# Staging of gather indices on the Pool engine in the first edge pass: copy granularity and its semaphore count

A Trainium2 kernel in raw Bass, reviewed for correctness before it was run.

## The reference

~~~python
import numpy as np
import jax
import jax.numpy as jnp
def _softmax(x, axis=-1):
    return jax.nn.softmax(x, axis=axis)
def _gelu(x):
    return jax.nn.gelu(x, approximate=True)
def _silu(x):
    return jax.nn.silu(x)
def _sigmoid(x):
    return jax.nn.sigmoid(x)
def _layernorm(x, axis=-1, eps=1e-05):
    m = jnp.mean(x, axis=axis, keepdims=True)
    v = jnp.var(x, axis=axis, keepdims=True)
    return (x - m) / jnp.sqrt(v + eps)
def _scatter_add(tgt, idx, src, axis=0):
    return tgt.at[idx].add(src)
def _segment_sum(src, seg, n):
    return jax.ops.segment_sum(src, seg, n)
kernel_name = 'mk_gnn_resnorm_d2_gnn_r8_5201cb'
def setup_inputs(seed: int=0):
    np.random.seed(seed)
    _w = jnp.asarray
    def _rec_inputs():
        import jax
        import jax.numpy as jnp
        _gk = jax.random.key(seed)
        x = -0.0009044 + 1 * jax.random.normal(jax.random.fold_in(_gk, 1), (12500, 32), jnp.float32)
        src = jax.random.randint(jax.random.fold_in(_gk, 2), (200000,), 0, 12500, jnp.int32)
        dst = jnp.minimum((12500 * jax.random.uniform(jax.random.fold_in(_gk, 3), (200000,)) ** 2.0).astype(jnp.int32), 99999)
        _o = jnp.argsort(dst, stable=True)
        src = src[_o]
        dst = dst[_o]
        edge_attr_10 = jax.random.uniform(jax.random.fold_in(_gk, 12), (200000, 10), jnp.float32, 0.0, 1)
        edge_attr_3 = 0.00109039 + 0.999626 * jax.random.normal(jax.random.fold_in(_gk, 13), (200000, 3), jnp.float32)
        edge_weight = jax.random.uniform(jax.random.fold_in(_gk, 14), (200000,), jnp.float32, 0.0, 0.999997)
        return (x, src, dst, edge_attr_10, edge_attr_3, edge_weight)
    x, src, dst, edge_attr_10, edge_attr_3, edge_weight = _rec_inputs()
    def _L0_gnn_setup():
        import jax, jax.numpy as jnp
        import numpy as np
        MUL = 16
        MOUT = 8
        TANH_GAIN = 1.593
        INV_SQRT3 = 0.5773502691896258
        PW_S = 0.17677669529663687
        PW_V = 0.25
        def _w3j_121():
            s2, s6 = (2 ** 0.5, 6 ** 0.5)
            M = np.zeros((5, 3, 3))
            M[0, 0, 1] = M[0, 1, 0] = 1 / s2
            M[1, 1, 2] = M[1, 2, 1] = 1 / s2
            M[2] = np.diag([-1.0, -1.0, 2.0]) / s6
            M[3, 0, 2] = M[3, 2, 0] = 1 / s2
            M[4] = np.diag([1.0, -1.0, 0.0]) / s2
            return jnp.asarray(np.transpose(M, (1, 0, 2)) / 5 ** 0.5, jnp.float32)
        W3J121 = _w3j_121()
        def _sph(edge_vec):
            n = edge_vec / jnp.linalg.norm(edge_vec, axis=1, keepdims=True)
            x, y, z = (n[:, 0], n[:, 1], n[:, 2])
            y1 = 3.0 ** 0.5 * n
            s15 = 15.0 ** 0.5
            y2 = jnp.stack([s15 * x * y, s15 * y * z, 5.0 ** 0.5 / 2 * (3 * z * z - 1), s15 * x * z, s15 / 2 * (x * x - y * y)], axis=1)
            return (y1, y2)
        def _forward(x, edge_src, edge_dst, edge_vec, emb, norm, W1, W2):
            N, E = (x.shape[0], edge_src.shape[0])
            xs = jnp.concatenate([x[edge_src, :8], x[edge_dst, :8]], axis=1)
            xv = jnp.concatenate([x[edge_src, 8:].reshape(E, 8, 3), x[edge_dst, 8:].reshape(E, 8, 3)], axis=1)
            y1, y2 = _sph(edge_vec)
            h = 2.0 ** 0.5 * jax.nn.relu(emb @ W1 / 10.0 ** 0.5)
            w = (h @ W2 / 16.0 ** 0.5).reshape(E, 7, MUL, MOUT)
            wa_s, wb_s, wa_g, wb_g, wc, wd, we = [w[:, i] for i in range(7)]
            s_out = PW_S * (jnp.einsum('eu,euw->ew', xs, wa_s) + INV_SQRT3 * jnp.einsum('eui,ei,euw->ew', xv, y1, wb_s))
            g_out = PW_S * (jnp.einsum('eu,euw->ew', xs, wa_g) + INV_SQRT3 * jnp.einsum('eui,ei,euw->ew', xv, y1, wb_g))
            v_out = PW_V * (INV_SQRT3 * jnp.einsum('eu,ek,euw->ewk', xs, y1, wc) + INV_SQRT3 * jnp.einsum('eui,euw->ewi', xv, wd) + jnp.einsum('eui,ea,iak,euw->ewk', xv, y2, W3J121, we))
            s_act = TANH_GAIN * jnp.tanh(s_out)
            gates = TANH_GAIN * jnp.tanh(g_out)
            edge_ftr = jnp.concatenate([s_act, (gates[:, :, None] * v_out).reshape(E, 24)], axis=1) * norm[:, None]
            return jax.ops.segment_sum(edge_ftr, edge_dst, num_segments=N)
        key = jax.random.key(seed)
        ks = jax.random.split(key, 8)
        N, E = (6250, 37500)
        return {'x': jax.random.normal(ks[0], (N, 32), jnp.float32), 'edge_src': jax.random.randint(ks[1], (E,), 0, N), 'edge_dst': jax.random.randint(ks[2], (E,), 0, N), 'edge_vec': jax.random.normal(ks[3], (E, 3), jnp.float32), 'emb': jax.random.uniform(ks[4], (E, 10), jnp.float32), 'norm': jax.random.uniform(ks[5], (E,), jnp.float32), 'W1': jax.random.normal(ks[6], (10, 16), jnp.float32), 'W2': jax.random.normal(ks[7], (16, 896), jnp.float32)}
    _L0_gnn_all = _L0_gnn_setup()
    _L0_gnn_in = {k: v for k, v in _L0_gnn_all.items() if k in ('W1', 'W2')}
    del _L0_gnn_all
    def _L1_gnn_setup():
        import jax, jax.numpy as jnp
        import numpy as np
        N_NODES = 12500
        N_EDGES = 200000
        DIM1 = 32
        LEAKY_SLOPE = 0.01
        key = jax.random.key(seed)
        k1, k2, k3, k4 = jax.random.split(key, 4)
        h = jax.random.normal(k1, (N_NODES, DIM1), dtype=jnp.float32)
        attn_w = jax.random.normal(k2, (2 * DIM1,), dtype=jnp.float32) * (1.0 / np.sqrt(2 * DIM1))
        src = jax.random.randint(k3, (N_EDGES,), 0, N_NODES, dtype=jnp.int32)
        dst = jax.random.randint(k4, (N_EDGES,), 0, N_NODES, dtype=jnp.int32)
        return {'h': h, 'attn_w': attn_w, 'src': src, 'dst': dst}
    _L1_gnn_all = _L1_gnn_setup()
    _L1_gnn_in = {k: v for k, v in _L1_gnn_all.items() if k in ('attn_w',)}
    del _L1_gnn_all
    return {'x': x, 'src': src, 'dst': dst, 'edge_attr_10': edge_attr_10, 'edge_attr_3': edge_attr_3, 'edge_weight': edge_weight, 'L0_gnn_W1': _L0_gnn_in['W1'], 'L0_gnn_W2': _L0_gnn_in['W2'], 'L1_gnn_attn_w': _L1_gnn_in['attn_w']}
def reference(x, src, dst, edge_attr_10, edge_attr_3, edge_weight, L0_gnn_W1, L0_gnn_W2, L1_gnn_attn_w):
    import jax
    import jax.numpy as jnp
    def _L0_gnn_ref(x, edge_src, edge_dst, edge_vec, emb, norm, W1, W2):
        import jax, jax.numpy as jnp
        import numpy as np
        MUL = 16
        MOUT = 8
        TANH_GAIN = 1.593
        INV_SQRT3 = 0.5773502691896258
        PW_S = 0.17677669529663687
        PW_V = 0.25
        def _w3j_121():
            s2, s6 = (2 ** 0.5, 6 ** 0.5)
            M = np.zeros((5, 3, 3))
            M[0, 0, 1] = M[0, 1, 0] = 1 / s2
            M[1, 1, 2] = M[1, 2, 1] = 1 / s2
            M[2] = np.diag([-1.0, -1.0, 2.0]) / s6
            M[3, 0, 2] = M[3, 2, 0] = 1 / s2
            M[4] = np.diag([1.0, -1.0, 0.0]) / s2
            return jnp.asarray(np.transpose(M, (1, 0, 2)) / 5 ** 0.5, jnp.float32)
        W3J121 = _w3j_121()
        def _sph(edge_vec):
            n = edge_vec / jnp.linalg.norm(edge_vec, axis=1, keepdims=True)
            x, y, z = (n[:, 0], n[:, 1], n[:, 2])
            y1 = 3.0 ** 0.5 * n
            s15 = 15.0 ** 0.5
            y2 = jnp.stack([s15 * x * y, s15 * y * z, 5.0 ** 0.5 / 2 * (3 * z * z - 1), s15 * x * z, s15 / 2 * (x * x - y * y)], axis=1)
            return (y1, y2)
        def _forward(x, edge_src, edge_dst, edge_vec, emb, norm, W1, W2):
            N, E = (x.shape[0], edge_src.shape[0])
            xs = jnp.concatenate([x[edge_src, :8], x[edge_dst, :8]], axis=1)
            xv = jnp.concatenate([x[edge_src, 8:].reshape(E, 8, 3), x[edge_dst, 8:].reshape(E, 8, 3)], axis=1)
            y1, y2 = _sph(edge_vec)
            h = 2.0 ** 0.5 * jax.nn.relu(emb @ W1 / 10.0 ** 0.5)
            w = (h @ W2 / 16.0 ** 0.5).reshape(E, 7, MUL, MOUT)
            wa_s, wb_s, wa_g, wb_g, wc, wd, we = [w[:, i] for i in range(7)]
            s_out = PW_S * (jnp.einsum('eu,euw->ew', xs, wa_s) + INV_SQRT3 * jnp.einsum('eui,ei,euw->ew', xv, y1, wb_s))
            g_out = PW_S * (jnp.einsum('eu,euw->ew', xs, wa_g) + INV_SQRT3 * jnp.einsum('eui,ei,euw->ew', xv, y1, wb_g))
            v_out = PW_V * (INV_SQRT3 * jnp.einsum('eu,ek,euw->ewk', xs, y1, wc) + INV_SQRT3 * jnp.einsum('eui,euw->ewi', xv, wd) + jnp.einsum('eui,ea,iak,euw->ewk', xv, y2, W3J121, we))
            s_act = TANH_GAIN * jnp.tanh(s_out)
            gates = TANH_GAIN * jnp.tanh(g_out)
            edge_ftr = jnp.concatenate([s_act, (gates[:, :, None] * v_out).reshape(E, 24)], axis=1) * norm[:, None]
            return jax.ops.segment_sum(edge_ftr, edge_dst, num_segments=N)
        return _forward(x, edge_src, edge_dst, edge_vec, emb, norm, W1, W2)
    def _L1_gnn_ref(h, attn_w, src, dst):
        import jax, jax.numpy as jnp
        import numpy as np
        N_NODES = 12500
        N_EDGES = 200000
        DIM1 = 32
        LEAKY_SLOPE = 0.01
        N, d = h.shape
        s_src = h @ attn_w[:d]
        s_dst = h @ attn_w[d:]
        e = s_src[src] + s_dst[dst]
        e = jnp.where(e >= 0, e, LEAKY_SLOPE * e)
        m = jax.ops.segment_max(e, dst, num_segments=N)
        ex = jnp.exp(e - m[dst])
        denom = jax.ops.segment_sum(ex, dst, num_segments=N)
        alpha = ex / denom[dst]
        out = jax.ops.segment_sum(h[src] * alpha[:, None], dst, num_segments=N)
        return out
    x = _layernorm(x + _L0_gnn_ref(x, src, dst, edge_attr_3, edge_attr_10, edge_weight, L0_gnn_W1, L0_gnn_W2), axis=-1)
    x = _layernorm(x + _L1_gnn_ref(x, L1_gnn_attn_w, src, dst), axis=-1)
    return x
_drawn_inputs = setup_inputs
def setup_inputs(seed=0):
    import zlib
    import numpy as np
    out = dict(_drawn_inputs(seed))
    spreads = {}
    factors = {}
    for name, (base, spread) in spreads.items():
        noise = np.random.default_rng([zlib.crc32(name.encode()), seed]).standard_normal(out[name].shape)
        drawn = base * np.exp(spread * noise) if base else spread * noise
        out[name] = jnp.asarray(drawn.astype(out[name].dtype))
    for name, factor in factors.items():
        out[name] = (out[name] * factor).astype(out[name].dtype)
    return out
~~~

## The kernel before

This version passed the check below.

Parts that the change does not touch are left out, as marked.

~~~python
import concourse.bass as bass
from concourse import mybir
from contextlib import ExitStack
def gnn_resnorm_kernel(nc, x, src, dst, emb, vec, weight, W1, W2, attn, out):
    f32 = mybir.dt.float32
    f32r = mybir.dt.float32r
    i32 = mybir.dt.int32
    ALU = mybir.AluOpType
    ACT = mybir.ActivationFunctionType
    AX = mybir.AxisListType
    N, DIM = x.shape
    E = src.shape[0]
    NEMB, HID = W1.shape
    P = 125
    PG = 128
    PS = 112
    EP = E // P
    NP = N // P
    assert P * EP == E and P * NP == N
    C = 40
    PAIRS = EP // (2 * C)
    GT = 4
    GW = GT * P
    GC = C // GT
    G2 = 2 * GC
    PW = 2 * GT
    PC = C // PW
    RING = 2 * PC
    NPIECES = EP // PW
    MO = 8
    NO = 6
    NOUT = NO * MO
    KF = 32
    SD = 48
    EW = 2 * SD
    NT = 2
    SB = 400
    EARLY = 5
    NZ = 16
    ZW = E * DIM // (PG * NZ)
    assert ZW * PG * NZ == E * DIM and ZW == E // 64
    NSB = E // SB
    ZROW = E + 200
    PAD = 256
    R1 = DIM + 2
    BIG = 3.0e38
    EPS = 1e-5
    TG = 1.593
    PW_S, PW_V, INV3 = 0.17677669529663687, 0.25, 0.5773502691896258
    KS = PW_S / HID ** 0.5
    KV = PW_V / HID ** 0.5
    C121 = 1.5 ** 0.5
    XC = 10
    CG = C - XC
    NG4 = 4
    KL = 25
    XP = XC * P
    FU = 20
    GS = KL * (DIM + 1) + 1
    PE2 = P + 1
    MAGIC = 1.5 * 2.0 ** 23
    FAR = 2.0 ** 100
# ... lines 63 to 68 left out
    with ctx:
        def sb(name, shape, dt=f32):
            return ctx.enter_context(nc.sbuf_tensor(name, shape, dt))
        def sem(name):
            return ctx.enter_context(nc.semaphore(name))
        def dram(name, shape, dt=f32):
            return nc.dram_tensor(name, shape, dt, kind="Internal").ap()
# ... lines 76 to 109 left out
        G_ps = [ctx.enter_context(nc.psum_tensor(f"G_ps{i}", [128, 1024], f32)) for i in range(2)]
        T_ps = [ctx.enter_context(nc.psum_tensor(f"T_ps{i}", [128, 512], f32)) for i in range(2)]
        R_ps = ctx.enter_context(nc.psum_tensor("R_ps", [128, 512], f32))
        Y_ps = ctx.enter_context(nc.psum_tensor("Y_ps", [128, 512], f32))
        src_i = sb("src_i", [PG, EP], i32)
        idx = sb("idx", [PG, RING * PW], i32)
        edge = sb("edge", [PG, RING * PW * EW])
        edge_c = edge[:, :].rearrange("p (c f) -> p c f", f=EW)
        all_sems = {}
        def S(name):
            if name not in all_sems:
                all_sems[name] = sem(name)
            return all_sems[name]
        with ExitStack() as st:
            def sbt(name, shape, dt=f32):
                return st.enter_context(nc.sbuf_tensor(name, shape, dt))
# ... lines 126 to 136 left out
            NF = 8
            NJ = 4
            NPH = NP // 2
            SPP = EP // SB
# ... lines 141 to 163 left out
            NSEL = 2 * PAIRS * XC
            SELB = NSEL // 4
# ... lines 166 to 168 left out
            with nc.Block() as block:
                @block.sync
                def _(sp):
                    by_rows(sp, dst_i[:, :], edges(dst, 1), S("a_dst"))
                    sp.wait_ge(S("a_idxz"), 2)
                    by_rows(sp, src_i[0:P, :], edges(src, 1), S("a_src"))
                    sp.dma_start(prev_i[1:P, :], dst.rearrange("(p c) -> p c", c=EP)[0:P - 1, EP - 1:EP], allow_slow_non_contiguous=True).then_inc(S("a_prev"), 16)
                    sp.wait_ge(S("a_zero"), 1)
# ... lines 177 to 205 left out
                def _(pool):
                    nc.gpsimd.memset(src_i[:, :], 0).then_inc(S("a_idxz"), 1)
                    nc.gpsimd.memset(blk_i[:, :], 0).then_inc(S("a_rowz"), 1)
                    nc.gpsimd.memset(last_i[:, :], 0).then_inc(S("a_rowz"), 1)
# ... lines 210 to 238 left out
                    def early(i):
                        for c in range(i * PW, (i + 1) * PW):
                            nc.gpsimd.indirect_dma_start(out=edge_c[:, c, 8:8 + DIM], out_offset=None, in_=xp_d,
                                                         in_offset=bass.IndirectOffsetOnAxis(src_i[:, c:c + 1], 0)).then_inc(S(f"b_gx{i}"), 16)
                    for i in range(EARLY - 1):
                        early(i)
# ... lines 245 to 270 left out
                def _(dve):
# ... lines 272 to 276 left out
                    V = nc.vector
# ... lines 278 to 382 left out
                    dve.wait_ge(S("a_src"), 32)
                    step(V.tensor_copy(ssel[:, :].rearrange("p (h c) -> p h c", c=XC), src_i[0:P, :].rearrange("p (h c) -> p h c", c=C)[:, :, CG:C]))
                    step(V.tensor_scalar(psel[:, :], ssel[:, :], 0.01, -0.495, ALU.mult, ALU.add))
                    step(V.tensor_scalar(psel[:, :], psel[:, :], MAGIC, None, ALU.add))
# ... lines 387 to 424 left out
                    pe.wait_ge(S("a_w2d"), 1)
                    for o in range(3 * MO):
                        last = nc.tensor.transpose(G_ps[0][:, o * HID:(o + 1) * HID], w2d[:, o * 128:(o + 1) * 128], ident[0:HID, 0:HID])
                    last.then_inc(S("a_wt"), 1)
                    pe.wait_ge(S("a_link"), 1)
                    nc.tensor.transpose(Y_ps[0:P, 0:P], link[:, :], ident[0:P, 0:P]).then_inc(S("a_linkT"), 1)
                    pe.wait_ge(S("a_sel"), 2)
                    for a in range(2):
                        for b in range(4):
                            last = nc.tensor.transpose(T_ps[a][0:SELB, b * P:(b + 1) * P], (psel, ksel)[a][:, b * SELB:(b + 1) * SELB], ident[0:P, 0:P])
                        last.then_inc(S("a_selp"), 1)
        with ExitStack() as st:
            def sbt(name, shape, dt=f32):
                return st.enter_context(nc.sbuf_tensor(name, shape, dt))
            def two(name, w, dt=f32):
                return [sbt(f"{name}_{h}", [P, w], dt) for h in range(2)]
            C1 = C + 1
            HW = 6 * KF
            xv = two("xv", C * DIM)
            xt = sbt("xt", [P, DIM * C1])
            ds = two("ds", DIM * C1)
            em = two("em", C * NEMB)
            dr = two("dr", C * 3)
            kp = two("kp", 8 * C1)
            drp = two("drp", C * 3)
            kpp = two("kpp", 8 * C1)
            nmp = two("nmp", C)
            tmp = sbt("tmp", [P, PW * 2 * 24])
            HL = [sbt(f"HL{h}", [P, PW * HW], f32r) for h in range(2)]
            FT = [sbt(f"FT{k}", [128, NT * GW], f32r) for k in range(2)]
            hid = [sbt(f"hid{k}", [128, GW]) for k in range(2)]
            prod = [[sbt(f"prod{k}_{i}", [128, 2 * GW]) for i in range(3)] for k in range(2)]
            rt = [sbt(f"rt{k}", [96, GW]) for k in range(2)]
            O = two("O", C1 * DIM)
            Z = two("Z", C1 * DIM)
            zr = sbt("zr", [P, C * DIM])
            th = sbt("th", [P, PW * 16])
            pa = sbt("pa", [P, PW * 24])
            pb = sbt("pb", [P, PW * 24])
            pg = sbt("pg", [P, PW * MO])
            NPC = DIM // 8
            NG = EP // GT
            NCH = 2 * PAIRS
            def slot(s):
                return edge_c[0:P, s * PW:(s + 1) * PW, :]
            def tiles(s):
                return slot(s).rearrange("p c (d k f) -> p c k d f", d=2, k=3)
            def half(h):
                return edge_c[0:P, h * C:(h + 1) * C, :]
            HLv = [a[:, :].rearrange("p (c k l d f) -> p c k l d f", k=3, l=2, d=2, f=16) for a in HL]
            tv = tmp[:, :].rearrange("p (cd a u) -> p cd a u", a=3, u=8)
            pav = pa[:, :].rearrange("p (c w a) -> p c w a", w=MO, a=3)
            pbv = pb[:, :].rearrange("p (c w a) -> p c w a", w=MO, a=3)
            pgv = pg[:, :].rearrange("p (c w) -> p c w", w=MO)
            cols = lambda a: a[:, :].rearrange("p (f c) -> p c f", c=C1)
            def some(n):
                return not isinstance(n, int) or n > 0
            def later(n):
                return not isinstance(n, int) or n > 1
            with nc.Block() as block:
                @block.sync
                def _(sp):
                    def hold(s, n):
                        sp.wait_ge(s, n)
                        sp.sem_inc(S("go"), 1)
                    def load(ch, h):
                        if later(ch):
                            hold(S("b_al"), ch * PC - PC)
                            hold(S("b_em"), ch * 2 - 2)
                            hold(S("b_sp"), ch * NPC - NPC)
                            hold(S("b_fs"), ch * NPC - NPC)
                        by_rows(sp, xv[h][:, :], xd_d.rearrange("(p c) f -> p (c f)", c=EP)[:, bass.ds(ch * C * DIM, C * DIM)], S(f"b_ld{h}"))
                        by_rows(sp, em[h][:, :], emb.rearrange("(p c) f -> p (c f)", c=EP)[:, bass.ds(ch * C * NEMB, C * NEMB)], S(f"b_ld{h}"))
                        by_rows(sp, dr[h][:, :], dir_d.rearrange("(p c) f -> p (c f)", c=EP)[:, bass.ds(ch * C * 3, C * 3)], S(f"b_ld{h}"))
                        by_rows(sp, kp[h][:, :].rearrange("p (a c) -> p a c", c=C1)[:, :, 1:],
                                edges(keep_d, 1)[:, bass.ds(ch * C, C)].rearrange("p (a c) -> p a c", a=1).broadcast_to([P, 8, C]), S(f"b_ld{h}"))
                    def load_post(ch, h, t):
                        if later(ch):
                            hold(S(f"b_z{h}"), t * NPC)
                        by_rows(sp, drp[h][:, :], dir_d.rearrange("(p c) f -> p (c f)", c=EP)[:, bass.ds(ch * C * 3, C * 3)], S(f"b_lp{h}"))
                        by_rows(sp, kpp[h][:, :].rearrange("p (a c) -> p a c", c=C1)[:, :, 1:],
                                edges(keep_d, 1)[:, bass.ds(ch * C, C)].rearrange("p (a c) -> p a c", a=1).broadcast_to([P, 8, C]), S(f"b_lp{h}"))
                        by_rows(sp, nmp[h][:, :], edges(weight, 1)[:, bass.ds(ch * C, C)], S(f"b_lp{h}"))
                    def store(ch):
                        hold(S("b_zr"), ch * NPC + NPC)
                        by_rows(sp, y0_d[0:E, :].rearrange("(p c) f -> p (c f)", c=EP)[:, bass.ds(ch * C * DIM, C * DIM)], zr[:, :], S("b_st"))
                    def turn(t, first=False, last=False):
                        for h in range(2):
                            ch = t * 2 + h
                            if not last:
                                load(ch + 2, h)
                            if not (first and h == 0) and not (last and h == 1):
                                load_post(ch + 1, 1 - h, t + h)
                            if not (first and h == 0):
                                store(ch - 1)
                    for h in range(2):
                        load(h, h)
                        load_post(h, h, 0)
                    turn(0, first=True)
                    with sp.Fori(1, PAIRS - 1) as t:
                        turn(t)
                    turn(PAIRS - 1, last=True)
                    store(NCH - 1)
                    sp.wait_ge(S("b_st"), 32 * NCH)
                @block.gpsimd
                def _(pool):
                    def hold(s, n):
                        pool.wait_ge(s, n)
                        pool.sem_inc(S("go"), 1)
                    def pace(p, c):
                        if c == 0:
                            hold(S("b_lo"), p + 1)
                        if c == 2 and (not isinstance(p, int) or p > 2):
                            hold(S("b_gs"), p * 2 - 4)
                        if c == 4:
                            hold(S("b_al"), p + 2)
                        if c == 6 and some(p):
                            hold(S("b_mul"), p * 6 - 4)
                    def turn(t):
                        fixed = isinstance(t, int)
                        for s in range(RING):
                            p = t * RING + s
                            for c in range(PW):
                                pace(p, c)
                                i = s * PW + c
                                if c == 0 and not fixed:
                                    nc.gpsimd.tensor_copy(idx[:, i:i + PW], src_i[:, bass.ds((p + RING) * PW, PW)]).then_inc(S("b_ix"), 1)
                                    hold(S("b_ix"), p - RING + 1)
                                col = src_i[:, (p + RING) * PW + c:(p + RING) * PW + c + 1] if fixed else idx[:, i:i + 1]
                                nc.gpsimd.indirect_dma_start(out=edge_c[:, i, 8:8 + DIM], out_offset=None, in_=xp_d,
                                                             in_offset=bass.IndirectOffsetOnAxis(col, 0)).then_inc(S(f"b_gx{s}"), 16)
                    for i in range(EARLY * PW, RING * PW):
                        nc.gpsimd.indirect_dma_start(out=edge_c[:, i, 8:8 + DIM], out_offset=None, in_=xp_d,
                                                     in_offset=bass.IndirectOffsetOnAxis(src_i[:, i:i + 1], 0)).then_inc(S(f"b_gx{i // PW}"), 16)
                    turn(0)
                    with pool.Fori(1, PAIRS - 1) as t:
                        turn(t)
                @block.scalar
                def _(act):
                    A = nc.scalar
                    HSCALE = (2.0 / NEMB) ** 0.5
                    def spread(i, ch, h, t):
                        act.wait_ge(S(f"b_ld{h}"), t * 128 + 128)
                        if some(ch):
                            act.wait_ge(S("b_fs"), ch * NPC)
                        A.activation(cols(xt)[:, 1:, i * 8:(i + 1) * 8], xv[h][:, :].rearrange("p (c f) -> p c f", f=DIM)[:, :, i * 8:(i + 1) * 8], ACT.Copy).then_inc(S("b_sp"), 1)
                    def place_emb(ch, h, t):
                        act.wait_ge(S(f"b_ld{h}"), t * 128 + 128)
                        if later(ch):
                            act.wait_ge(S("b_lo"), ch * PC - PC)
                        ev = em[h][:, :].rearrange("p (c f) -> p c f", f=NEMB)
                        A.activation(half(h)[:, :, 40:48], ev[:, :, 0:8], ACT.Copy).then_inc(S("b_em"), 1)
                        A.activation(half(h)[:, :, SD + 40:SD + 32 + NEMB], ev[:, :, 8:NEMB], ACT.Copy).then_inc(S("b_em"), 1)
                    def place_dst(i, ch, h):
                        act.wait_ge(S("b_fs"), ch * NPC + i + 1)
                        if later(ch):
                            act.wait_ge(S("b_lo"), ch * PC - PC)
                        A.activation(half(h)[:, :, SD + 8 + i * 8:SD + 16 + i * 8], cols(ds[h])[:, 1:, i * 8:(i + 1) * 8], ACT.Copy).then_inc(S("b_dc"), 1)
                    def gather_sums(i, ch, h, t):
                        act.wait_ge(S(f"b_z{h}"), t * NPC + i + 1)
                        if some(ch):
                            act.wait_ge(S("b_st"), ch * 32)
                        A.activation(zr[:, :].rearrange("p (c f) -> p c f", f=DIM)[:, :, i * 8:(i + 1) * 8], cols(Z[h])[:, 1:, i * 8:(i + 1) * 8], ACT.Copy).then_inc(S("b_zr"), 1)
                    def high(p, s, ch):
                        act.wait_ge(S("b_al"), p + 1)
                        act.wait_ge(S("b_em"), ch * 2 + 2)
                        if later(p):
                            act.wait_ge(S("b_T"), p * 2 * NT - 2 * NT)
                        for d in range(2):
                            A.activation(HLv[s % 2][:, :, :, 0, d], tiles(s)[:, :, :, d], ACT.Copy).then_inc(S("b_hi"), 1)
                    def out_of_T(n, k, i):
                        act.wait_ge(S("b_T"), n * NT + i + 1)
                        if i == 0 and later(n):
                            act.wait_ge(S("b_G"), n * 3 - 3)
                        A.activation(FT[k][:, i * GW:(i + 1) * GW], T_ps[i][:, 0:GW], ACT.Copy).then_inc(S("b_FT"), 1)
                    def relu(n, k):
                        act.wait_ge(S("b_H"), n + 1)
                        if later(n):
                            act.wait_ge(S("b_mul"), n * 3 - 3)
                        A.activation(hid[k][:, :], T_ps[0][:, 0:GW], ACT.Relu, scale=HSCALE).then_inc(S("b_hid"), 1)
                    def out_of_R(n, k):
                        act.wait_ge(S("b_R"), n + 1)
                        if later(n):
                            act.wait_ge(S("b_Y"), n - 1)
                        A.activation(rt[k][:, :], R_ps[0:96, 0:GW], ACT.Copy).then_inc(S("b_rt"), 1)
                    def tanh(m):
                        act.wait_ge(S("b_Y"), m * 2 + 2)
                        if some(m):
                            act.wait_ge(S("b_gs"), m * 2)
                        A.activation(th[:, :].rearrange("p (c f) -> p c f", f=16),
                                     Y_ps[0:P, 0:PW * NOUT].rearrange("p (c f) -> p c f", f=NOUT)[:, :, 0:16], ACT.Tanh).then_inc(S("b_th"), 1)
                    def turn(t, first=False, last=False):
                        for g in range(G2):
                            n, k, gc, h = t * G2 + g, g % 2, g % GC, g // GC
                            ch = t * 2 + h
                            if k == 0 and not (last and g + 4 >= G2):
                                s = (g + 4) // 2
                                high(t * RING + s, s % RING, t * 2 + s // PC)
                            if k == 1 and not (first and g < 3):
                                tanh(t * RING + (g - 3) // 2)
                            if not (first and g == 0):
                                out_of_R(n - 1, 1 - k)
                            if not (last and h == 1):
                                if gc == 0:
                                    place_emb(ch + 1, 1 - h, t + h)
                                if gc in (3, 4):
                                    place_dst(2 * gc - 6, ch + 1, 1 - h)
                                    place_dst(2 * gc - 5, ch + 1, 1 - h)
                            if not last and gc in (6, 7):
                                spread(2 * gc - 12, ch + 2, h, t + 1)
                                spread(2 * gc - 11, ch + 2, h, t + 1)
                            if not (first and h == 0) and gc in (5, 8):
                                i = 0 if gc == 5 else 2
                                gather_sums(i, ch - 1, 1 - h, t - 1 + h)
                                gather_sums(i + 1, ch - 1, 1 - h, t - 1 + h)
                            if not (last and g >= G2 - 2):
                                for i in range(NT):
                                    out_of_T(n + 2, k, i)
                                relu(n + 2, k)
                    act.wait_ge(S("b_init"), 6)
                    for i in range(NPC):
                        spread(i, 0, 0, 0)
                    place_emb(0, 0, 0)
                    for i in range(NPC):
                        place_dst(i, 0, 0)
                    for p in range(2):
                        high(p, p, 0)
                    for i in range(NPC):
                        spread(i, 1, 1, 0)
                    for n in range(2):
                        for i in range(NT):
                            out_of_T(n, n, i)
                        relu(n, n)
                    turn(0, first=True)
                    with act.Fori(1, PAIRS - 1) as t:
                        turn(t)
                    turn(PAIRS - 1, last=True)
                    out_of_R(NG - 1, 1)
                    tanh(NPIECES - 1)
                    for i in range(NPC):
                        gather_sums(i, NCH - 1, 1, PAIRS - 1)
                @block.tensor
                def _(pe):
                    Tn = nc.tensor
                    def transposes(n, g, p, i):
                        if i == 0:
                            if g % 2 == 0:
                                pe.wait_ge(S("b_lo"), p + 1)
                            if some(n):
                                pe.wait_ge(S("b_hid"), n)
                        if i == 1 and some(n):
                            pe.wait_ge(S("b_FT"), n * NT)
                        for c in range(GT):
# ... lines 678 to 712 left out
                    def turn(t, first=False, last=False):
                        for g in range(G2):
                            n, k = t * G2 + g, g % 2
                            before = not (first and g == 0)
                            more1 = not (last and g == G2 - 1)
                            more2 = not (last and g >= G2 - 2)
                            g2, p2 = (g + 2) % G2, t * RING + (g + 2) // 2
                            product(n, k, 2)
                            if before:
# ... lines 722 to 747 left out
                def _(dve):
                    V = nc.vector
                    def carry_x(ch, h):
                        dve.wait_ge(S("b_fs"), ch * NPC)
                        V.tensor_copy(cols(xt)[:, 0, :], cols(ds[1 - h])[:, C, :]).then_inc(S("b_cx"), 1)
                    def fill(i, ch, h):
                        dve.wait_ge(S("b_sp"), ch * NPC + i + 1)
# ... lines 755 to 758 left out
                        part = slice(i * 8 * C1, (i + 1) * 8 * C1)
                        V.tensor_tensor_scan(out=ds[h][:, part], data0=kp[h][:, :], data1=xt[:, part],
                                             initial=0.0, op0=ALU.mult, op1=ALU.add).then_inc(S("b_fs"), 1)
                    def turned(p, s, ch, h, t):
                        dve.wait_ge(S(f"b_gx{s}"), t * 16 * PW + 16 * PW)
                        dve.wait_ge(S("b_dc"), ch * NPC + NPC)
                        dve.wait_ge(S(f"b_ld{h}"), t * 128 + 128)
                        if some(p):
                            dve.wait_ge(S("b_al"), p)
                        c0 = s % PC * PW
                        nv = dr[h][:, c0 * 3:(c0 + PW) * 3].rearrange("p (c a u) -> p c a u", a=3, u=1).broadcast_to([P, PW, 3, 8])
                        for d in range(2):
                            ev = slot(s)[:, :, d * SD + 16:d * SD + 40].rearrange("p c (a u) -> p c a u", a=3)
# ... lines 772 to 782 left out
                    def multiply(n, k, i):
# ... lines 784 to 789 left out
                        V.tensor_tensor(prod[k][i][:, :].rearrange("p (a e) -> p a e", a=2), gv,
                                        hid[k][:, :].rearrange("p (a e) -> p a e", a=1).broadcast_to([128, 2, GW]), ALU.mult).then_inc(S("b_mul"), 1)
                    yv = Y_ps[0:P, 0:PW * NOUT].rearrange("p (c f) -> p c f", f=NOUT)
                    thv = th[:, :].rearrange("p (c f) -> p c f", f=16)
                    def post(i, m, h, q, t):
                        c0 = q * PW
                        nrm = nmp[h][:, c0:c0 + PW].rearrange("p (c w) -> p c w", w=1).broadcast_to([P, PW, MO])
                        ov = cols(O[h])[:, 1 + c0:1 + c0 + PW, :]
                        if i == 0:
                            if q == 0:
                                dve.wait_ge(S(f"b_lp{h}"), t * 96 + 96)
                            dve.wait_ge(S("b_th"), m + 1)
                            V.tensor_tensor(pav, yv[:, :, 16:24].rearrange("p c (w a) -> p c w a", a=1).broadcast_to([P, PW, MO, 3]),
                                            drp[h][:, c0 * 3:(c0 + PW) * 3].rearrange("p (c w a) -> p c w a", w=1, a=3).broadcast_to([P, PW, MO, 3]),
                                            ALU.mult).then_inc(S("b_pa"), 1)
                            if some(m):
# ... lines 806 to 811 left out
                        if i == 2:
                            dve.wait_ge(S("b_yr"), m * 2 + 2)
                            V.tensor_tensor(ov[:, :, 8:32].rearrange("p c (w a) -> p c w a", a=3), pbv,
                                            pgv.rearrange("p c (w a) -> p c w a", a=1).broadcast_to([P, PW, MO, 3]), ALU.mult).then_inc(S("b_o"), 1)
                    def carry_sums(ch, h, t):
                        if not isinstance(t, int) or t + h > 0:
                            dve.wait_ge(S(f"b_z{1 - h}"), (t + h) * NPC)
                        V.tensor_copy(cols(O[h])[:, 0, :], cols(Z[1 - h])[:, C, :]).then_inc(S("b_cs"), 1)
                    def sums(i, ch, h):
                        if i == 0:
                            dve.wait_ge(S("b_cs"), ch + 1)
                            dve.wait_ge(S("b_o"), ch * PC + PC)
                            if later(ch):
                                dve.wait_ge(S("b_zr"), ch * NPC - NPC)
# ... lines 826 to 828 left out
                    def turn(t, first=False, last=False):
                        for g in range(G2):
                            n, k, gc, h = t * G2 + g, g % 2, g % GC, g // GC
                            ch = t * 2 + h
                            with_post = k == 1 and not (first and g < 3)
                            pq = (g - 3) // 2
                            pm, ps = t * RING + pq, pq % RING
                            pt = t if pq >= 0 else t - 1
                            multiply(n, k, 0)
                            multiply(n, k, 1)
                            if with_post:
                                post(0, pm, ps // PC, ps % PC, pt)
                            multiply(n, k, 2)
                            if k == 1:
                                q = (g + 5) // 2
                                more = not (last and q >= RING)
                                s, tq = q % RING, t + q // RING
                                if more:
                                    turned(t * RING + q, s, t * 2 + q // PC, s // PC, tq)
                                if with_post:
                                    post(1, pm, ps // PC, ps % PC, pt)
                                if more:
                                    along(t * RING + q, s)
                                if with_post:
                                    post(2, pm, ps // PC, ps % PC, pt)
                            elif not (last and g + 4 >= G2):
                                q = (g + 4) // 2
                                low(t * RING + q, q % RING)
                            if not (last and h == 1):
                                if gc == 0:
                                    carry_x(ch + 1, 1 - h)
                                if gc in (0, 2):
                                    fill(gc, ch + 1, 1 - h)
                                    fill(gc + 1, ch + 1, 1 - h)
                            if not (first and h == 0):
                                if gc == 2:
                                    carry_sums(ch - 1, 1 - h, t - 1 + h)
# ... lines 866 to 886 left out
                    for i in range(3):
                        post(i, NPIECES - 1, 1, PC - 1, PAIRS - 1)
                    carry_sums(NCH - 1, 1, PAIRS - 1)
                    for i in range(NPC):
# ... lines 891 to 894 left out
        NPIECE = 4
        KP = NP // NPIECE
# ... lines 897 to 899 left out
        def layer_norm(dve, step, i, v, out_v, sq_t, st, base):
            V = nc.vector
# ... lines 902 to 914 left out
        tb = [both.enter_context(nc.sbuf_tensor(f"tb{l}", [P, NG4 * GS], f32r)) for l in range(2)]
        far = both.enter_context(nc.sbuf_tensor("far", [KL, FU * KL], f32r))
        assert NG4 * KL == NP and KP == KL and NPIECE == NG4
        with ExitStack() as st:
            def sbt(name, shape, dt=f32):
                return st.enter_context(nc.sbuf_tensor(name, shape, dt))
# ... lines 921 to 930 left out
            with nc.Block() as block:
# ... lines 932 to 957 left out
                def _(dve):
# ... lines 959 to 963 left out
                    V = nc.vector
# ... lines 965 to 1005 left out
        with ExitStack() as st:
            def sbt(name, shape, dt=f32):
                return st.enter_context(nc.sbuf_tensor(name, shape, dt))
            def two(name, w, dt=f32):
                return [sbt(f"{name}_{h}", [P, w], dt) for h in range(2)]
            T1 = DIM + 1
            idx = [sbt(f"idxb_{h}", [PG, C], i32) for h in range(2)]
            gx = [sbt(f"gxb_{h}", [PG, C * T1]) for h in range(2)]
            hot = [sbt(f"hot_{h}", [P, NG4 * XP + 2], f32r) for h in range(2)]
# ... lines 1015 to 1017 left out
            FUS = ((0, FU, FU * KL), (FU, T1, (T1 - FU) * KL + 1))
            SLOTS = [(G_ps[0][:, 0:512], G_ps[0][:, 512:1024]), (G_ps[1][:, 0:512], G_ps[1][:, 512:1024]),
                     (T_ps[0][:, :], T_ps[1][:, :]), (R_ps[:, :], Y_ps[:, :])]
            NS = len(SLOTS)
# ... lines 1022 to 1031 left out
            FS = T1 // 3
            dec = sbt("dec", [P, FS * C1])
            wx = sbt("wx", [P, T1 * C1])
            Z = two("Zb", T1 * C1)
# ... lines 1036 to 1038 left out
            with nc.Block() as block:
                @block.sync
                def _(sp):
                    def load_nodes(ch, h):
                        if not isinstance(ch, int):
                            sp.wait_ge(S("d_hot"), ch * 5 - 5)
                            sp.sem_inc(S("go"), 1)
                        for a, t in ((0, nodes[h]), (1, nodek[h])):
                            rows = sel_d[a].rearrange("i p -> (i p)")[bass.ds(ch * XP, XP)].rearrange("(a f) -> a f", a=1).broadcast_to([t.shape[0], XP])
                            if a == 0:
                                by_rows(sp, t, rows, S(f"d_nd{h}"))
                            else:
                                sp.dma_start(t, rows).then_inc(S(f"d_nd{h}"), 16)
                    def load(ch, h, t):
# ... lines 1053 to 1055 left out
                        sp.sem_inc(S("go"), 1)
                        by_rows(sp, idx[h][0:P, :], edges(src, 1)[:, bass.ds(ch * C, C)], S(f"d_idx{h}"))
                        by_rows(sp, sdr[h][:, :], sd_d.rearrange("(p c) a -> p (c a)", c=EP)[:, bass.ds(ch * C, C)], S(f"d_ld{h}"))
                        by_rows(sp, kp[h][:, :], edges(keep_d, 1)[:, bass.ds(ch * C, C)], S(f"d_ld{h}"))
                    def store(ch, h, t):
                        sp.wait_ge(S(f"d_zr{h}"), t * 2 + 2)
                        by_rows(sp, y1_d[0:E, :].rearrange("(p c) f -> p (c f)", c=EP)[:, bass.ds(ch * C * R1, C * R1)], zr[h][:, :], S(f"d_st{h}"))
                    sp.wait_ge(S("d_idxz"), 2)
                    for h in range(2):
# ... lines 1065 to 1076 left out
                def _(pool):
                    for h in range(2):
                        nc.gpsimd.memset(idx[h][:, :], 0).then_inc(S("d_idxz"), 1)
                    def fetch(t, first=False):
                        for h in range(2):
                            pool.wait_ge(S(f"d_idx{h}"), t * 32 + 32)
                            pool.sem_inc(S("go"), 1)
                            if not (first and h == 0):
                                pool.wait_ge(S("d_col"), (t * 2 + h) * XC - 1)
                                pool.sem_inc(S("go"), 1)
                            for c in range(CG):
# ... lines 1088 to 1090 left out
                                nc.gpsimd.indirect_dma_start(out=gx[h][:, c * T1:(c + 1) * T1], out_offset=None, in_=tab_d,
                                                             in_offset=bass.IndirectOffsetOnAxis(idx[h][:, c:c + 1], 0)).then_inc(S(f"d_gx{h}"), 16)
                    fetch(0, first=True)
                    with pool.Fori(1, PAIRS) as t:
# ... lines 1095 to 1131 left out
                def _(dve):
                    V = nc.vector
                    STEPS = 6
                    def one_hot(ch, h, t):
                        dve.wait_ge(S(f"d_nd{h}"), t * 48 + 48)
                        if not isinstance(ch, int):
                            dve.wait_ge(S("d_col"), (ch - 1) * XC)
                        for g in range(NG4):
# ... lines 1140 to 1212 left out
        with ExitStack() as st:
            def sbt(name, shape, dt=f32):
                return st.enter_context(nc.sbuf_tensor(name, shape, dt))
# ... lines 1216 to 1224 left out
            with nc.Block() as block:
# ... lines 1226 to 1245 left out
                def _(dve):
# ... lines 1247 to 1251 left out
                    V = nc.vector
# ... lines 1253 to 1295 left out
_INS = ["x", "src", "dst", "edge_attr_10", "edge_attr_3", "edge_weight", "L0_gnn_W1", "L0_gnn_W2", "L1_gnn_attn_w"]
def kernel(**inputs):
# ... lines 1298 to 1303 left out
    for name in _INS:
        a = _np.ascontiguousarray(inputs[name])
        arrays[f"in_{name}"] = a
        args.append(nc.dram_tensor(f"in_{name}", a.shape, _mybir.dt.from_np(a.dtype), kind="ExternalInput").ap())
    shape = inputs["x"].shape
    args.append(nc.dram_tensor("out_0", shape, _mybir.dt.float32, kind="ExternalOutput").ap())
# ... lines 1310 to 1313 left out
~~~

## The change

Inside the rolled loop, each indirect gather takes its row numbers from the fixed tile `idx`, which is refilled from the resident `src_i` at a loop-dependent offset. The change refills it one half ring at a time, 40 columns per copy, where it used to copy 8 columns per piece. That leaves two Pool copies and two `b_ix` holds per trip where there were ten of each, so Pool spends less time between gathers. The hold value is rescaled to two increments per trip.

~~~diff
--- before.py
+++ after.py
@@ -546,11 +546,11 @@
                             p = t * RING + s
                             for c in range(PW):
                                 pace(p, c)
                                 i = s * PW + c
-                                if c == 0 and not fixed:
-                                    nc.gpsimd.tensor_copy(idx[:, i:i + PW], src_i[:, bass.ds((p + RING) * PW, PW)]).then_inc(S("b_ix"), 1)
-                                    hold(S("b_ix"), p - RING + 1)
+                                if c == 0 and s % PC == 0 and not fixed:
+                                    nc.gpsimd.tensor_copy(idx[:, i:i + C], src_i[:, bass.ds((p + RING) * PW, C)]).then_inc(S("b_ix"), 1)
+                                    hold(S("b_ix"), t * 2 + s // PC - 1)
                                 col = src_i[:, (p + RING) * PW + c:(p + RING) * PW + c + 1] if fixed else idx[:, i:i + 1]
                                 nc.gpsimd.indirect_dma_start(out=edge_c[:, i, 8:8 + DIM], out_offset=None, in_=xp_d,
                                                              in_offset=bass.IndirectOffsetOnAxis(col, 0)).then_inc(S(f"b_gx{s}"), 16)
                     for i in range(EARLY * PW, RING * PW):
~~~

## The check

The check is the build for the chip, then a run in the instruction-level simulator with its race detector on. The run must end, and the outputs must be finite and agree with the reference within bounds. The ways it can end:

A. it passes
B. a data race: two accesses to the same memory (SBUF, PSUM or DRAM) that nothing orders, a PSUM bank conflict among them
C. a semaphore race: a wait that different increments can meet, or an increment or clear that is not ordered with a wait and can change what the wait sees
D. deadlock or hang: instructions wait on each other for ever, whether the build finds the cycle, the simulator stops, or the run times out
E. NaN or inf turns up in an output or on the way
F. wrong values: finite, but they differ from the reference by more than the check allows
G. a read of memory that was never written or still holds another tile's data, or an access out of bounds
H. the build refuses the kernel: no space, an operand or instruction that the hardware rules do not allow, or a check of the builder such as low-precision accumulation
I. the chip stops the program with an error

## The review, before the run

Constants: EP=1600, C=40, PAIRS=20, PW=8, PC=5, RING=10. `idx` is [128, 80], and the rolled loop runs t=1..18.

**Indices and shapes: safe.** Copies run at s=0 and s=5, so `idx[:, i:i + C]` is columns 0..39 and 40..79. The source starts at (10t+s+10)*8, which is 80(t+1) or 80(t+1)+40. At t=18, s=5 it ends at 1600, exactly EP. Column s*8+c receives the same value as before. `turn(0)` and the prologue still read `src_i` directly. Rows 125..127 of `src_i` are zeroed by the memset.

**Semaphore counts: safe.** `b_ix` gets two increments per trip. The waits `t * 2 + s // PC - 1` give 1, 2 at t=1, then 3, 4, up to 36 at t=18. Only Pool increments and waits in the code shown. Each hold is met by the copy just before it, so no new cycle arises.

**Copy to gather (RAW): safe.** The hold follows the copy, and the next 40 gathers follow the hold in Pool order.

**`edge_c` reuse: unchanged.** `pace(p, c)` still runs for every piece and column, and the `b_gx{s}` increments are the same.

**Reuse of `idx` under gathers in flight (WAR): the doubtful place.** Each gather names `idx[:, i:i+1]` as its offset operand, and its completion is signalled only by `b_gx{s}`. Pool never waits on `b_gx`; DVE does, in `turned`. Pool learns of completion through DVE's increments, above all `b_lo` and `b_al`.

Before, the copy for slot s followed `hold(S("b_lo"), p + 1)`. `low(p)` follows `turned(p)`, which waits `b_gx{s}` to `t * 16 * PW + 16 * PW`. The old gather on that slot, and its use of those eight index columns, was therefore proved finished.

Now take t=2, s=0, p=20. Pool holds `b_lo` >= 21 and overwrites index columns for slots 0..4. These were used at t=1 by the gathers for pieces 20..24.

On DVE, at t=1, `turned(20)` is at g=15, `low(20)` at g=16 and `turned(21)` at g=17. So `b_lo`=21 proves only the gather of piece 20.

The other Pool waits do not help:
- The last `b_al` hold, at p=19, asks for 21, which proves `along(20)`.
- The last `b_mul` hold asks for 110, meaning multiply n=36, i=1. The last `turned` before that is at n=35, which is piece 20.
- `b_gs` >= 34 concerns older pieces.

Nothing orders completion of the gathers for pieces 21..24 before the write to columns 8..39. At s=5 the same holds for pieces 26..29 and columns 48..79. Sharing the issuing queue does not help: the Trainium skill's "DMA: Bandwidth & Descriptors" says DMAs on one queue are not ordered by position, and only the full completion semaphore shows that a transfer is done.

**What could excuse it.** The same page says Q7 cores compute the descriptors of a GpSimd DMA. If the offsets count as read by Pool at issue, the `b_ix` hold that lies between the old gathers and the new copy protects them. If they count as operands of the asynchronous DMA until `b_gx` fires, this is an unordered write after read. The code does not settle which. `idx` having one column per ring entry fits the cautious reading, though it is also convenient static indexing.

The values would probably be right in either case, because those gathers were issued many pieces earlier. A failure would therefore come from the race detector rather than the comparison. A direct repair is to make Pool wait for `b_gx` of all five slots before the wide copy, or to give `idx` a second generation.

**Numerics: safe.** Indices stay below 12500, so the int32 copy would be exact even if it went through fp32.

The least trusted line is `nc.gpsimd.tensor_copy(idx[:, i:i + C], ...)`.

Chances: A 0.37, B 0.54, C 0.02, D 0.02, E 0.005, F 0.02, G 0.01, H 0.01, I 0.005.

Forecast: B

## The result

The version failed with a data race.

~~~text
RaceCondition: Single-core race (core 0)
WRITE(idx) without proper synchronization with prior op READ(idx) that updates b_gx1 to 272, but this WRITE only waited on b_gx1 >= 256.
Prior Instruction I-2478 :  PL DMACopy out=[dt.float32@edge_set+776:[[7680, 128], [1, 32]]] in=[dt.float32@xp_d_set:[[32, 12500], [1, 32]], dt.int32@idx_set+8:[[80, 128], [1, 1]], R[Pool_last_index_2476]] queue=qPoolDynamic mode=Copy oob_is_err=True cce_op=AluOpType.bypass single_packet=False ant_dge_precooked=False  update:S[b_gx1]+=16
Current Instruction I-2419 :  PL TensorCopy out=[dt.int32@idx_set:[[80, 128], [1, 40]]] in=[dt.int32@src_i_set:R[Pool_tmp_2426][[1600, 128], [1, 40]]]  update:S[b_ix]++1
~~~

## The repair

A later version passed the same check. Against the failing version:

~~~diff
--- before.py
+++ after.py
@@ -542,18 +542,20 @@
                             hold(S("b_mul"), p * 6 - 4)
                     def turn(t):
                         fixed = isinstance(t, int)
                         for s in range(RING):
                             p = t * RING + s
                             for c in range(PW):
                                 pace(p, c)
                                 i = s * PW + c
                                 if c == 0 and s % PC == 0 and not fixed:
+                                    for q in range(s, s + PC):
+                                        hold(S(f"b_gx{q}"), t * 16 * PW + 16 * PW)
                                     nc.gpsimd.tensor_copy(idx[:, i:i + C], src_i[:, bass.ds((p + RING) * PW, C)]).then_inc(S("b_ix"), 1)
                                     hold(S("b_ix"), t * 2 + s // PC - 1)
                                 col = src_i[:, (p + RING) * PW + c:(p + RING) * PW + c + 1] if fixed else idx[:, i:i + 1]
                                 nc.gpsimd.indirect_dma_start(out=edge_c[:, i, 8:8 + DIM], out_offset=None, in_=xp_d,
                                                              in_offset=bass.IndirectOffsetOnAxis(col, 0)).then_inc(S(f"b_gx{s}"), 16)
                     for i in range(EARLY * PW, RING * PW):
                         nc.gpsimd.indirect_dma_start(out=edge_c[:, i, 8:8 + DIM], out_offset=None, in_=xp_d,
                                                      in_offset=bass.IndirectOffsetOnAxis(src_i[:, i:i + 1], 0)).then_inc(S(f"b_gx{i // PW}"), 16)
                     turn(0)
~~~

## Why

The fault is that one wide copy now refills `idx` columns for five slots, while the wait in front of it covers only one of them:

`if c == 0 and s % PC == 0 and not fixed:`
`nc.gpsimd.tensor_copy(idx[:, i:i + C], src_i[:, bass.ds((p + RING) * PW, C)]).then_inc(S("b_ix"), 1)`

Each indirect gather names `idx[:, i:i+1]` as its offset operand. The detector treats that read as open until the gather's increment of `b_gx{s}` is waited for. Pool has no `b_gx` wait of its own; it learns of completion through DVE.

**What ordered the old version.** Its copy for piece p refilled only slot s, after `hold(S("b_lo"), p + 1)`. On DVE, `low` for piece p follows `turned` for piece p, and `turned` waits for `t * 16 * PW + 16 * PW` on `b_gx{s}`. That wait covers the previous gathers of the same slot, and so all readers of the eight columns about to be overwritten.

**The numbers in the message.** Each slot gets 8 gathers of 16 per round, which is 128.
- After the prologue and `turn(0)`, `b_gx1` stands at 256.
- The first gather of slot 1 at t=1 raises it to 272. The message agrees: the offset operand is `idx_set+8`, column 8, and the output is `edge_set+776`, which is 8·96+8.
- The write covers 40 columns from offset 0, so it is an s=0 copy. The next one after that gather is at t=2, with p=20.
- Its hold asks for `b_lo` >= 21. On DVE at t=1, `turned` for piece 20 is at g=15, `low` for piece 20 at g=16 and `turned` for piece 21 at g=17.
- The latest wait on `b_gx1` that this proves is therefore the one for piece 11, which is 128+128 = 256. Piece 21's wait, 384, comes later.

This is the "only waited on b_gx1 >= 256" of the message. Slot 0 is not named because `turned` for piece 20 covers it. By the same count slots 2 to 4 were exposed too, and so were slots 6 to 9 at the s=5 copy. The run reported only the first pair.

**The repair.** These two lines remove it:

`for q in range(s, s + PC):`
`hold(S(f"b_gx{q}"), t * 16 * PW + 16 * PW)`

At t=2 they wait for 384 on each of the five slots, which is exactly prologue + turn 0 + turn 1. The gathers that would push a slot beyond 384 come after the copy in Pool's program, so later increments cannot stand in for missing ones. This is a real order: it proves that every reader of the 40 columns has finished before the write. It adds no cycle, because the awaited gathers were issued a trip earlier. At t=1 the wait is for 256. There it guards nothing in `idx`, since the prologue and `turn(0)` read `src_i` directly.

**Not involved.** The rescaled `hold(S("b_ix"), t * 2 + s // PC - 1)` orders the copy before the new gathers, and the repair left it as it was. The copy's width, its source offset and the `pace` holds were also left unchanged.

**Not settled.** The run stopped at the race, so no output of the failing version was compared. Whether the repaired version is faster than the original is not shown. Besides the holds of `pace`, it has two copies but twelve holds per trip, against ten copies and ten holds.

## On a chip

Not settled. The Trainium skill's page "DMA: Bandwidth & Descriptors" says Q7 cores compute the descriptors of a GpSimd DMA, but nothing shown says when the index column is read; if that is at descriptor generation, harm looks unlikely, since by the code at least 40 later gathers lie between any reader and the overwriting copy. If an index were read after the overwrite, the gather would fetch another valid node's row and give wrong values without an error.

## The review in hindsight

The review was right. The deciding step was to ask what `hold(S("b_lo"), p + 1)` proves at t=2, p=20. It placed `turned` for pieces 20 and 21 at g=15 and g=17 with `low` for piece 20 between them, and concluded that "`b_lo`=21 proves only the gather of piece 20". The tool named the first slot beyond that, slot 1. The checks of the `b_al`, `b_mul` and `b_gs` holds dealt with Pool's other waits through which an order might have come about.

The first of the two repairs it proposed, that Pool wait for `b_gx` of all five slots before the wide copy, is the one that passed.

Its remaining doubt was whether a gather's offsets count as read at issue or until `b_gx` fires, and it gave 0.37 to a pass on that account. The message answers this for the checker: the gather lists `idx_set+8` as an input, and that read ends with the increment of `b_gx1`. The remark that the values would probably be right was not tested by any run.

## What to carry to other kernels

When several small refills of a buffer are merged into one wide one, list every reader of the wider range and check that the wait in front proves each of them done; a wait for one piece need not cover the pieces after it. Treat the offset column of an indirect DMA as in use until that DMA is known to be complete, as the race detector does here; a wait on its semaphore shows that, and where several DMAs in flight share the semaphore, the count to wait for is the total of all of them. Where completion is learned through another engine, work out in numbers which wait of that engine the hold actually implies.
